# A change to a kernel

A Trainium2 kernel in raw Bass. Each change is traced through the code before it is run; then its result is given, and at the end why.

## The inputs

From the reference program:

~~~python
kernel_name = 'mk_prb_d4_jaxref_r8_e15e8f'
~~~

The reference program's inputs, by name, type and shape:

~~~text
L0_attn_x: float32 [4, 1024, 128]
L0_attn_ln_w: float32 [128]
L0_attn_ln_b: float32 [128]
L0_attn_f_inW: float32 [512, 128]
L0_attn_f_convW: float32 [256, 1, 4]
L0_attn_f_convb: float32 [256]
L0_attn_f_xprojW: float32 [40, 256]
L0_attn_f_dtW: float32 [256, 8]
L0_attn_f_dtb: float32 [256]
L0_attn_f_A_log: float32 [256, 16]
L0_attn_f_Dskip: float32 [256]
L0_attn_f_outW: float32 [128, 256]
L0_attn_b_inW: float32 [512, 128]
L0_attn_b_convW: float32 [256, 1, 4]
L0_attn_b_convb: float32 [256]
L0_attn_b_xprojW: float32 [40, 256]
L0_attn_b_dtW: float32 [256, 8]
L0_attn_b_dtb: float32 [256]
L0_attn_b_A_log: float32 [256, 16]
L0_attn_b_Dskip: float32 [256]
L0_attn_b_outW: float32 [128, 256]
L0_attn_proj_W: float32 [128, 256]
L0_attn_proj_b: float32 [128]
L0_ffn_gate_w: float32 [8, 128]
L0_ffn_gate_b: float32 [8]
L0_ffn_expert_w: float32 [8, 128, 128]
L0_ffn_expert_b: float32 [8, 128]
L1_attn_w_q: float32 [128]
L1_attn_w_k: float32 [128]
L1_attn_w_v: float32 [128]
L1_attn_w_o: float32 [128]
L1_ffn_w1: float32 [8, 512, 128]
L1_ffn_b1: float32 [8, 512]
L1_ffn_w2: float32 [8, 128, 512]
L1_ffn_b2: float32 [8, 128]
L2_attn_W_in: float32 [812, 128]
L2_attn_W_out: float32 [128, 256]
L2_attn_dt_bias: float32 [4]
L2_attn_B_bias: float32 [4, 128]
L2_attn_C_bias: float32 [4, 128]
L2_attn_B_norm_w: float32 [128]
L2_attn_C_norm_w: float32 [128]
L2_attn_D_param: float32 [4]
L2_ffn_weight: float32 [128, 128]
L2_ffn_alpha: float32 [1]
L2_ffn_bias: float32 [128]
L3_attn_W_qkv: float32 [128, 384]
L3_attn_b_qkv: float32 [384]
L3_attn_W_out: float32 [128, 128]
L3_attn_b_out: float32 [128]
L3_ffn_router_w: float32 [8, 128]
L3_ffn_w1: float32 [8, 512, 128]
L3_ffn_b1: float32 [8, 512]
L3_ffn_w2: float32 [8, 128, 512]
L3_ffn_b2: float32 [8, 128]
~~~

## The kernel

This version passes the check below. Parts that the changes do not touch are left out, as marked.

~~~python
import itertools
from contextlib import ExitStack
import numpy as np
import concourse.bass as bass
from concourse import mybir
from concourse.alu_op_type import AluOpType as ALU
ACT = mybir.ActivationFunctionType
F32 = mybir.dt.float32
BF16 = mybir.dt.bfloat16
AX_X = mybir.AxisListType.X
ds = bass.ds
P = 128
B, S, D = 4, 1024, 128
TOK = B * S
NT = TOK // P
CH = 512
# ... lines 17 to 21 left out
        self.sem = k.sem(name)
# ... lines 23 to 26 left out
    def at(self, n):
        return n + (self.base + 1)
# ... lines 29 to 32 left out
        self.sem, self.base = k.step_sems[engine], k.step_base[engine]
# ... lines 34 to 51 left out
    def at(self, name, *rounds):
        off, strides = self.pos[name]
        assert len(rounds) == len(strides), name
        v = self.base + off + 1
        for r, s in zip(rounds, strides):
            v = r * s + v
        return v
    def done(self, ins, name):
        self.emitted.append(name)
        assert self.order[:len(self.emitted)] == self.emitted, (name, self.order[len(self.emitted) - 1])
        ins.then_inc(self.sem, 1)
# ... lines 63 to 72 left out
    def sem(self, name):
        return self.ctx.enter_context(self.nc.semaphore(name))
    def sb(self, name, shape, dt=F32, ctx=None):
        return (ctx or self.ctx).enter_context(self.nc.sbuf_tensor(name, shape, dt))
def when(eng, steps, name, *rounds):
    eng.wait_ge(steps.sem, steps.at(name, *rounds))
# ... lines 79 to 83 left out
        self.sem, self.next = k.sem(name), 0
    def seed(self, eng):
        eng.sem_inc(self.sem, self.lead * len(self.names))
    def at(self, name, n):
        return n * len(self.names) + (self.lead * len(self.names) + self.names.index(name) + 1)
    def done(self, ins, name):
        assert self.names[self.next] == name, (self.names[self.next], name)
        self.next = (self.next + 1) % len(self.names)
        ins.then_inc(self.sem, 1)
SMALL = 12
def load_stage(k):
    nc, ins = k.nc, k.ins
    k.x_tm = k.sb("x_tm", [P, NT, D])
    k.xnT = k.sb("xnT", [P, TOK])
    k.ident = k.sb("ident", [P, P])
# ... lines 99 to 101 left out
    k.ps = k.ctx.enter_context(nc.psum_tensor("ps", [P, 8, CH], F32))
    k.s_load, k.s_x = k.sem("s_load"), [k.sem(f"s_x{g}") for g in range(NT // 4)]
    steps = Steps(k, "pool", ["ones", "one", "eps", "halfpi", "zero"])
    with nc.Block() as block:
        @block.sync
        def _(sp):
            x = ins["x"].rearrange("b (j p) d -> p (b j) d", p=P)
            for g, loaded in enumerate(k.s_x):
                sp.dma_start(k.x_tm[:, g * 4:g * 4 + 4, :], x[:, g * 4:g * 4 + 4, :]).then_inc(loaded, 16)
                if g == 0:
                    sp.dma_start(k.ident[:], ins["ident"]).then_inc(k.s_load, 16)
# ... lines 113 to 131 left out
def norm_stage(k, tag, src, keep=None, loads=None):
    nc = k.nc
    with ExitStack() as ctx:
# ... lines 135 to 145 left out
        with nc.Block() as block:
# ... lines 147 to 188 left out
            def _(pe):
                with pe.Fori(0, rounds) as i:
                    for u in range(2):
                        when(pe, V, f"xn{u}", i)
                        when(pe, A, f"xnT{u}", i - 1)
                        for t in range(4):
                            ins = pe.transpose(k.ps[:, u, t * P:(t + 1) * P], xn[:, u, t, :], k.ident[:])
                        T.done(ins, f"tr{u}")
            if keep is not None:
                @block.gpsimd
                def _(pool):
                    with pool.Fori(0, rounds) as i:
                        for u in range(2):
                            when(pool, V, f"xn{u}", i)
                            hold(k, pool)
                            tiles = ds(i * 8 + u * 4, 4)
                            G.done(pool.tensor_copy(keep[:, tiles, :], xn[:, u, :, :]), f"keep{u}")
        for s in (V, A, T, G):
            s.close()
DI, NS, RANK, CONV = 2 * D, 16, D // 16, 4
HALF = DI // P
PAD = CONV - 1
ROW = S + 2 * PAD
NT_S = S // CH
# ... lines 213 to 219 stand in the diff
    def at(self, name, i):
        return i * len(self.names) + self.names.index(name) + 1
    def done(self, ins, name, i):
        self.count += 1
        assert self.count == self.at(name, i), (name, i)
        ins.then_inc(self.sem, 1)
def mamba_weights(k, ctx, E):
    ins = k.ins
    sb = lambda x, shape, dt=F32: k.sb("m_" + x, shape, dt, ctx=ctx)
    W = {"inz": sb("inw_z", [P, 2, DI]), "wk": E["wk"],
         "xw": sb("xprojw", [P, 2, HALF, 2 * NS + RANK]), "dtw": sb("dtw", [2 * NS + RANK, 2, DI]),
         "col": sb("col", [P, 2, 3, HALF]), "An": sb("A", [P, 2, HALF, NS]), "pw": sb("projw", [P, 2, D]),
         "hC": sb("hC", [P, NBUF, HALF, CH]), "loaded": k.sem("m_weights")}
    W["inx"], W["outw"] = (W["hC"][:, NBUF - 1, c, :].rearrange("p (d n) -> p d n", d=2) for c in range(HALF))
    flat3 = lambda x: x.rearrange("p c n -> p (c n)")
    E["gate"], E["hot"] = (flat3(W["hC"][:, n])[:, 0:c * NT * NE] for n, c in ((0, 1), (1, 2)))
    E["work"], E["m"] = flat3(W["hC"][:, 0])[:, NT * NE:3 * NT * NE], flat3(W["hC"][:, 1])[:, 2 * NT * NE:2 * NT * NE + 3 * NT]
# ... lines 237 to 239 left out
    at = 2 * NT * NE + 3 * NT
    for name, size in (("grow", NT), ("shift", NT), ("gw", NE), ("gb", NE), ("iota", NE)):
        E[name] = flat3(W["hC"][:, 1])[:, at:at + size]
# ... lines 243 to 256 left out
RESIDUAL = 6
# ... lines 258 to 263 left out
def front_stage(k, pad, W, loads, E, gating, rest):
    nc, ins = k.nc, k.ins
    with ExitStack() as ctx:
        sb = lambda x, shape, dt=F32: k.sb("f0_" + x, shape, dt, ctx=ctx)
        ln = sb("ln", [P, 2])
        stats, tmp = sb("stats", [P, NT, 6]), sb("tmp", [P, 6, NT])
        mean, rstd, again, both = (sb(x, [P, NT]) for x in ("mean", "rstd", "rstd_again", "rstd_both"))
        grow, shift = E["grow"], E["shift"]
        rows = sb("rows", [P, 4, 4, D])
        parts, first = NT // 4, 2
# ... lines 274 to 286 left out
        with nc.Block() as block:
# ... lines 288 to 303 left out
            def _(dve):
# ... lines 305 to 332 left out
                def normalize(n):
# ... lines 334 to 336 left out
                    scale = both if kind == "a" else rstd
# ... lines 338 to 375 left out
            def _(act):
# ... lines 377 to 382 left out
                def evacuate(n):
# ... lines 384 to 386 left out
                    if kind == "a":
                        b, t = divmod(g * CH, S)
                        t = act.activation(pad[:, b * ROW + PAD + t:b * ROW + PAD + t + CH], bank, ACT.Identity,
                                           scale=ln[:, 0:1], bias=ln[:, 1:2])
# ... lines 391 to 401 left out
            def _(pool):
                def residual(g):
                    when(pool, V, f"w{g}b")
                    G.done(add_normalized(k, pool, E, g), f"res{g}")
                ends = pad[:].rearrange("p (b r) -> p b r", b=B)
                G.done(pool.memset(ends[:, :, 0:PAD], 0.0), "ends0")
                G.done(pool.memset(ends[:, :, ROW - PAD:], 0.0), "ends1")
                for h in range(2):
# ... lines 410 to 413 left out
                    if h == 0:
                        when(pool, G, "shift0")
                        for g in range(first):
                            residual(g)
                when(pool, G, "shift1")
                for g in range(first, RESIDUAL):
                    residual(g)
        for s in (V, A, T, G):
            s.close()
def mamba_stage(k, pad, W, E):
    nc, ins = k.nc, k.ins
    with ExitStack() as ctx:
        sb = lambda x, shape, dt=F32: k.sb("m_" + x, shape, dt, ctx=ctx)
        inz, wk, xw, dtw, col, An, pw = (W[x] for x in ("inz", "wk", "xw", "dtw", "col", "An", "pw"))
        inx, outw, hC = (W[x] for x in ("inx", "outw", "hC"))
        wc = sb("wc", [P, 2, HALF, D])
        diag = sb("diag", [P, 2, HALF, P])
        u, zs = sb("u", [P, 2, HALF, S]), sb("zs", [P, 2, HALF, S])
        delta, du = sb("delta", [P, 2, HALF, S]), sb("du", [P, 2, HALF, S])
# ... lines 433 to 443 stand in the diff
        s_C = [k.sem(f"m_rowC{x}") for x in range(4)]
        TOP = Steps(k, "dve", top2_names("g") + ["both", "cnt"])
        G_FRONT = Steps(k, "pool", [f"res{g}" for g in range(RESIDUAL, NT // 4)])
        setup_pe, setup_act, setup_dve = k.sem("m_setup_pe"), k.sem("m_setup_act"), k.sem("m_setup_dve")
        CT = [f"{c}{t}" for c in range(HALF) for t in range(NT_S)]
        PE_PREP = Marks(k, "m_pe_prep", [f"xc{x}" for x in CT] + ["xdb0", "xdb1"] + [f"dt{x}" for x in CT]
                        + [f"z{x}" for x in CT])
        PE_SKIP = Marks(k, "m_pe_skip", ["D0", "D1"])
        PE_OUT = Marks(k, "m_pe_out", ["out0", "out1"])
# ... lines 453 to 462 stand in the diff
        def parts(n):
            return n // STEPS0, n // NS % NT_S, n % NS
        def pool_steps(n):
            return n // NS * len(POOL_STATES) + sum(s < n % NS for s in POOL_STATES)
        def weighed(n):
            if n % NS in POOL_STATES:
                return hc_pool, pool_steps(n) + 1
            return hc_dve, n - pool_steps(n) + 1
        def sums_to(n):
            s = n % NS
            return n + 1 + (s in POOL_STATES) - (s - 1 in POOL_STATES)
# ... lines 474 to 479 stand in the diff
                def store(i):
                    sp.wait_ge(A_PREP.sem, A_PREP.at("xdb1", i))
                    sp.dma_start(bc[i], xdb[0:2 * NS, :]).then_inc(s_store, 16)
                store(0)
                for n in range(NST):
                    i, x, s = parts(n)
                    if n % STEPS0 == 0:
                        sp.wait_ge(s_store, 16 * (i + 1))
                    if n >= 4:
# ... lines 489 to 498 stand in the diff
                    if n == B * STEPS0:
                        sp.wait_ge(PE_PREP.sem, PE_PREP.at("xc11", B - 1))
                        sp.dma_start(E["ew"], ins["L0f_expertT"]).then_inc(E["experts"], 16)
                sp.wait_ge(E["experts"], 16)
                for x in range(4):
                    sp.wait_ge(s_B[x], 16 * NST // 4)
                    sp.wait_ge(s_C[x], 16 * NST // 4)
            @block.tensor
            def _(pe):
                for d in range(2):
                    for c in range(HALF):
                        mm = pe.matmul(ps[:, bankP, (d * HALF + c) * P:(d * HALF + c + 1) * P],
                                       outw[:, d, c * P:c * P + P], pw[:, d, :], start=True, stop=True)
                mm.then_inc(setup_pe, 1)
                pe.wait_ge(setup_dve, 6)
                pe.wait_ge(setup_act, 2)
                reader = [None, None]
                def take(bank, sem, count):
                    if reader[bank]:
                        pe.wait_ge(*reader[bank])
                    reader[bank] = (sem, count)
                    return ps[:, bankP + bank, :]
                def conv(i, c, t):
                    d, b = ITEMS[i]
                    o = take(1 - t, A_PREP.sem, A_PREP.at(f"u{c}{t}", i))
# ... lines 524 to 528 left out
                def low(i, t):
                    d = ITEMS[i][0]
                    pe.wait_ge(A_PREP.sem, A_PREP.at("u11", i))
                    o = take(1 - t, A_PREP.sem, A_PREP.at(f"xdb{t}", i))
# ... lines 533 to 536 left out
                def step_size(i, c, t):
                    d = ITEMS[i][0]
                    pe.wait_ge(A_PREP.sem, A_PREP.at(f"xdb{t}", i))
                    o = take(1 - t, A_PREP.sem, A_PREP.at(f"abs{c}{t}", i))
                    PE_PREP.done(pe.matmul(o, dtw[2 * NS:, d, c * P:c * P + P], xdb[2 * NS:, t * CH:t * CH + CH],
                                           start=True, stop=True), f"dt{c}{t}", i)
                def gate(i, c, t):
                    d, b = ITEMS[i]
                    o = take(t, A_PREP.sem, A_PREP.at(f"z{c}{t}", i))
# ... lines 546 to 548 left out
                def skip(i, x):
                    d = ITEMS[i][0]
                    pe.wait_ge(A_PREP.sem, A_PREP.at("u11", i))
                    if (i, x) > (0, 0):
                        pe.wait_ge(V_LATE.sem, V_LATE.at("g0", i) if x else V_LATE.at("g1", i - 1))
                    for c in range(HALF):
                        mm = pe.matmul(ps[:, bankY + c, :], diag[:, d, c, :], u[:, i % 2, c, chunk(i, x)],
                                       start=True, stop=False)
                    PE_SKIP.done(mm, f"D{x}", i)
                def add_up(n):
                    pe.wait_ge(*weighed(n))
                    for c in range(HALF):
                        mm = pe.matmul(ps[:, bankY + c, :], k.ident[:], hC[:, n % NBUF, c, :],
                                       start=False, stop=n % NS == NS - 1)
                    mm.then_inc(summed, 1)
# ... lines 564 to 575 stand in the diff
                        conv(0, c, t)
                for t in range(NT_S):
                    low(0, t)
                for c in range(HALF):
                    for t in range(NT_S):
                        step_size(0, c, t)
                for c in range(HALF):
                    for t in range(NT_S):
                        gate(0, c, t)
                for n in range(NST):
                    i, x, s = parts(n)
                    q = n % STEPS0
# ... lines 588 to 593 left out
                    if i + 1 < N:
# ... lines 595 to 610 left out
            def _(act):
                act.activation(An[:], An[:], ACT.Exp).then_inc(setup_act, 1)
                act.wait_ge(setup_pe, 1)
                act.copy(wc[:].rearrange("p d c n -> p (d c n)"), ps[:, bankP, :]).then_inc(setup_act, 1)
                def inputs(i, c):
                    d = ITEMS[i][0]
                    for t in range(NT_S):
                        act.wait_ge(PE_PREP.sem, PE_PREP.at(f"xc{c}{t}", i))
                        if c == 0 and t == 0 and i >= 2:
                            act.wait_ge(G_PREP.sem, G_PREP.at("du1", i - 2))
                            act.wait_ge(PE_SKIP.sem, PE_SKIP.at("D1", i - 2))
                        A_PREP.done(act.activation(u[:, i % 2, c, t * CH:t * CH + CH], ps[:, bankP + 1 - t, :], ACT.Silu,
                                                   bias=col[:, d, 0, c:c + 1]), f"u{c}{t}", i)
                def rows(i):
                    for t in range(NT_S):
# ... lines 626 to 629 left out
                        A_PREP.done(act.copy(xdb[:, t * CH:t * CH + CH], ps[0:2 * NS + RANK, bankP + 1 - t, :]), f"xdb{t}", i)
                def step_parts(i, c):
                    d = ITEMS[i][0]
                    for t in range(NT_S):
                        cols = slice(t * CH, t * CH + CH)
                        act.wait_ge(PE_PREP.sem, PE_PREP.at(f"dt{c}{t}", i))
                        if c == 0 and t == 0 and i >= 1:
# ... lines 637 to 643 stand in the diff
                                                   bias=col[:, d, 1, c:c + 1]), f"abs{c}{t}", i)
                def step_exp(i):
                    act.wait_ge(A_PREP.sem, A_PREP.at("abs11", i))
                    A_PREP.done(act.activation(soft[:], soft[:], ACT.Exp, scale=-1.0), "exp", i)
                def step_log(i):
                    act.wait_ge(A_PREP.sem, A_PREP.at("exp", i))
                    A_PREP.done(act.activation(soft[:], soft[:], ACT.Ln, bias=k.one), "ln", i)
                def gate(i, c):
                    for t in range(NT_S):
                        act.wait_ge(PE_PREP.sem, PE_PREP.at(f"z{c}{t}", i))
                        if c == 0 and t == 0 and i >= 2:
# ... lines 655 to 685 stand in the diff
                step_parts(0, 0)
                step_parts(0, 1)
                step_exp(0)
                step_log(0)
                gate(0, 0)
                gate(0, 1)
                act.wait_ge(setup_dve, 7)
# ... lines 693 to 699 stand in the diff
                        if q == 15:
                            rows(i + 1)
                        if q in (18, 22):
                            step_parts(i + 1, (q - 18) // 4)
                        if q == 23:
                            step_exp(i + 1)
                        if q == 24:
                            step_log(i + 1)
                        if q == 28:
                            gate(i + 1, 0)
                    if q == 1 and i > 0:
# ... lines 711 to 717 stand in the diff
                    cols = chunk(i, x)
                    pool.wait_ge(V_PREP.sem, V_PREP.at(f"delta{x}", i))
                    if x == 0 and i >= 2:
# ... lines 721 to 742 stand in the diff
                    G_FRONT.done(add_normalized(k, pool, E, g), f"res{g}")
                inputs(0, 0)
                for n in range(NST):
                    i, q = divmod(n, STEPS0)
                    product(n)
# ... lines 748 to 751 left out
                    if q == 29 and i + 1 < N:
# ... lines 753 to 755 left out
            def _(dve):
                for d in range(2):
                    dve.tensor_tensor(wk[:, d], wk[:, d], inx[:, d, :].unsqueeze(1).to_broadcast([P, CONV, DI]),
                                      ALU.mult).then_inc(setup_dve, 1)
                    for c in range(HALF):
# ... lines 761 to 767 stand in the diff
                TOP.done(dve.tensor_reduce(E["cnt"][:], E["work"][:, 0].rearrange("p t e -> p e t"), AX_X, ALU.add), "cnt")
                def add_soft(i, x):
                    dve.wait_ge(A_PREP.sem, A_PREP.at("ln", i))
                    cols = chunk(i, x)
                    V_PREP.done(dve.tensor_tensor(delta[:, i % 2, :, cols], delta[:, i % 2, :, cols], soft[:, :, cols], ALU.add),
                                f"delta{x}", i)
                def gate(i, x):
                    dve.wait_ge(summed, step(i, x, NS))
# ... lines 776 to 822 stand in the diff
                        weigh(n)
# ... lines 824 to 830 stand in the diff
    return [f"{tag}_{x}" for x in ("m1", "eq1", "w1", "i1", "hot1", "less", "m2", "eq2", "w2", "i2", "hot2")]
def top2(dve, V, tag, v, work, hot, m, iota):
    wide = lambda x: x.unsqueeze(2).to_broadcast([P, NT, NE])
    iotas = iota.unsqueeze(1).to_broadcast([P, NT, NE])
    steps = iter(top2_names(tag))
# ... lines 836 to 851 left out
    sb = lambda x, shape, dt=F32: k.sb("e0_" + x, shape, dt, ctx=ctx)
# ... lines 853 to 859 left out
def moe0_stage(k, E, loads):
    nc = k.nc
    with ExitStack() as ctx:
        sb = lambda x, shape, dt=F32: k.sb("e0_" + x, shape, dt, ctx=ctx)
        scale, col = sb("scale", [P, NE]), sb("bias", [P, NE])
# ... lines 865 to 868 left out
        half, parts = NT // 2, NT // 4
# ... lines 870 to 885 left out
        with nc.Block() as block:
# ... lines 887 to 923 left out
            def _(dve):
# ... lines 925 to 937 left out
                def residual(i):
                    when(dve, T, f"back{i}")
                    x = k.x_tm[:, i * 4:i * 4 + 4, :]
                    step(dve.tensor_tensor(x, x, k.ps[:, 4 + i % 2, :].rearrange("p (t d) -> p t d", d=D), ALU.add), f"x{i}")
                    for j in range(i * 4, i * 4 + 4):
                        bn = dve.bn_stats(stats[:, j, :], k.x_tm[:, j, :])
                    V.done(bn, f"bn{i}")
# ... lines 945 to 960 left out
                step(dve.tensor_scalar(scale[:], k.ps[:, 6, 0:NE], 1.0 / (2 * TOK), None, ALU.mult), "scale")
# ... lines 962 to 979 left out
            def _(act):
                def relu(i, e):
# ... lines 982 to 985 left out
                    A.done(act.activation(r[:, n % 4, :], k.ps[:, n % 4, :], ACT.Relu, scale=scale[:, e:e + 1],
                                          bias=col[:, e:e + 1]), f"relu{i}{e}")
# ... lines 988 to 1016 left out
HEADS, HD = 16, D // 16
# ... lines 1018 to 1023 left out
def expert_pieces():
    first, last = [], []
# ... lines 1026 to 1043 left out
def layer1_weights(k, ctx):
    ins = k.ins
    sb = lambda x, shape, dt=F32: k.sb("l1_" + x, shape, dt, ctx=ctx)
    W = {"w": sb("w", [P, 4]), "head": sb("head", [P, P]), "w1": sb("w1", [P, NE, DFF]),
# ... lines 1048 to 1061 left out
def layer1_stage(k, W, loads):
    nc = k.nc
    with ExitStack() as ctx:
        sb = lambda x, shape, dt=F32: k.sb("l1_" + x, shape, dt, ctx=ctx)
# ... lines 1066 to 1093 left out
        done = lambda q: [f"sign%d%d" % completed(q)] if completed(q) else []
# ... lines 1095 to 1103 left out
        with nc.Block() as block:
            block.sync(loads)
            @block.vector
            def _(dve):
# ... lines 1108 to 1133 left out
                def bias(e):
# ... lines 1135 to 1204 left out
            def _(pe):
# ... lines 1206 to 1220 left out
                def second(e, b):
# ... lines 1222 to 1256 left out
            def _(act):
                def gelu(e, f):
# ... lines 1259 to 1261 left out
                    A.done(act.activation(h[:, e % NHID, f, :], k.ps[:, bank_h + f % 2, :], ACT.Gelu,
                                          bias=W["b1"][:, e, f:f + 1]), f"gelu{e}{f}")
# ... lines 1264 to 1282 left out
                for e in early:
                    for b in range(B):
                        w = act.activation(rows[:, e, b, :], k.x_tm[:, b * NE + e, :], ACT.Identity, scale=rstd[:, e, b:b + 1],
                                           bias=shift[:, e, b:b + 1])
# ... lines 1287 to 1316 left out
def mamba3_gates_stage(k, L):
    nc = k.nc
    with ExitStack() as ctx:
        sb = lambda x, shape, dt=F32: k.sb("g2_" + x, shape, dt, ctx=ctx)
# ... lines 1321 to 1353 left out
        with nc.Block() as block:
# ... lines 1355 to 1418 left out
            def _(act):
# ... lines 1420 to 1424 left out
                def deviation(u):
                    when(act, V, f"ss{u}")
                    A.done(act.activation(ssq[:, u * 8:u * 8 + 8], ssq[:, u * 8:u * 8 + 8], ACT.Sqrt, scale=1.0 / P,
                                          bias=k.eps), f"std{u}")
# ... lines 1429 to 1478 left out
                step(dve.tensor_scalar(wsum[:, 1:2], k.ps[:, 7, 0:1], 1.0 / (P * P), 0.7, ALU.mult, ALU.mult), "delta")
# ... lines 1480 to 1495 left out
                step(dve.tensor_tensor(t1[:], t1[:], t3[:], ALU.add), "sp")
# ... lines 1497 to 1559 left out
                    pool.tensor_tensor(x, x, L["bias"][:].unsqueeze(1).to_broadcast([P, CPB, D]), ALU.add)
# ... lines 1561 to 1566 left out
def mamba3_chunks_stage(k, L):
    nc = k.nc
    with ExitStack() as ctx:
        sb = lambda x, shape, dt=F32: k.sb("c2_" + x, shape, dt, ctx=ctx)
# ... lines 1571 to 1600 left out
        with nc.Block() as block:
# ... lines 1602 to 1697 left out
            def _(act):
                for stream in (RA, SA):
                    stream.seed(act)
                def step(r, s, b, u):
# ... lines 1702 to 1706 left out
                    if s is not None:
# ... lines 1708 to 1713 left out
                        for hd in range(H2):
                            t = act.activation(wt[:, 1 - u, hd, :], L["strict"][:], ACT.Identity,
                                               scale=L["v"][:, ds(s, 1), hd], bias=L["wdiag"][:, ds(s, 1), hd])
# ... lines 1717 to 1784 left out
def layer2_weights(k, ctx):
    ins, s_w = k.ins, k.sem("s_g2_weights")
    sb = lambda x, shape, dt=F32: k.sb("l2_" + x, shape, dt, ctx=ctx)
    L = {"winT": sb("winT", [P, SM0 + NSM]), "woutT": sb("woutT", [P, 2, D]), "hbias": sb("hbias", [P, 2, H2, P]),
         "bias": sb("bias", [P, D]), "maskneg": sb("maskneg", [P, P]), "strict": sb("strict", [P, P]),
# ... lines 1790 to 1792 left out
    def weights(sp):
        loads = [(L["winT"][:], ins["L2a_winT"]), (L["ternary"][:], ins["L2f_weightT"]),
                 (L["woutT"][:], ins["L2a_woutT"].rearrange("(c p) n -> p c n", p=P)),
                 (L["shift"][:], ins["shift"]), (L["corner"][:], ins["corner"]),
                 (L["maskneg"][:], ins["maskneg"]), (L["strict"][:], ins["strict"]),
                 (L["dt_bias"][:], ins["L2a_dt_bias"].partition_broadcast(P)),
                 (L["D"][:], ins["L2a_D_param"].partition_broadcast(P)),
                 (L["norm_w"][:], ins["L2a_norm_w"].partition_broadcast(P)),
                 (L["hbias"][:], ins["L2a_head_bias"].partition_broadcast(P)),
                 (L["keep"][:], ins["keep"].partition_broadcast(P)),
                 (L["alpha"][:], ins["L2f_alpha"].partition_broadcast(P)),
                 (L["bias"][:], ins["L2f_bias"].partition_broadcast(P))]
        for dst, src in loads:
            sp.dma_start(dst, src).then_inc(s_w, 16)
        sp.wait_ge(s_w, 16 * len(loads))
# ... lines 1808 to 1810 left out
        sb = lambda x, shape, dt=F32: k.sb("l2_" + x, shape, dt, ctx=ctx)
        L.update({x: sb(x, [P, NT, H2]) for x in ("adt", "cum", "wdiag", "v", "wb", "cend")})
        L.update(weff=sb("weff", [P, D]), winD=sb("winD", [P, H2, HP]), zs=sb("zs", [P, 2, TOK]), bc=sb("bc", [P, NT, 2 * P]),
                 sin=sb("sin", [P, NT, H2 * NANG]), cos=sb("cos", [P, NT, H2 * NANG]))
# ... lines 1815 to 1874 left out
    if bb is not None and g in (4, 5) and (bb, g) != (B - 1, 4):
# ... lines 1876 to 1880 left out
    if bb is not None and g in (8, 9) and (bb, g) != (B - 1, 8):
# ... lines 1882 to 1937 left out
def attn3_stage(k, R):
    nc, ins = k.nc, k.ins
    with ExitStack() as ctx:
        sb = lambda x, shape, dt=F32: k.sb("a3_" + x, shape, dt, ctx=ctx)
# ... lines 1942 to 1969 left out
        work, hot, tot, incl, pos, seg, pr, cmp, m3, den, slot, tiles, ends, te = (
# ... lines 1971 to 1990 left out
        masked, max_done, parts = k.sem("a3_masked"), k.sem("a3_max_done"), k.sem("a3_parts")
# ... lines 1992 to 2019 left out
        def bank_free(pe, n):
            i = n - last_two
            if i in (3, 4):
                pe.wait_ge(s_read, s_at["S", NI - 1, len(SU) - 1] + 1)
# ... lines 2024 to 2027 left out
        with nc.Block() as block:
            @block.sync
            def _(sp):
                def store(b, first=0, landed=s_st):
                    for c, M in enumerate((AH, AM, AL)):
                        for n, x in enumerate("qk"):
                            sp.wait_ge(M.sem, M.at(x, b))
                            sp.dma_start(R["qk"][n, b * NG + first:b * NG + NG, c].rearrange("g d h s -> g (d h) s"),
                                         part_of[n][first * P // NG:, c, :]).then_inc(landed[n], 16)
# ... lines 2037 to 2050 left out
                def stacks(c):
# ... lines 2052 to 2062 left out
                    for r in range(2):
                        for row, w in RUNS:
# ... lines 2065 to 2070 left out
                            sp.dma_start(ks[u][rows].rearrange("p h s -> p (h s)"),
                                         kk.unsqueeze(0).to_broadcast([w, HD, 2 * S])).then_inc(s_qk[u], 16)
                def maxima(c):
                    u = c % 4
                    sp.wait_ge(parts, c + 1)
# ... lines 2076 to 2136 left out
            def _(pe):
# ... lines 2138 to 2150 left out
                def route(i):
                    bank = take_s("G")
                    pe.wait_ge(t_read, t_at["N", i] + 1)
# ... lines 2154 to 2188 left out
                def turn_max(c):
                    bank = take_s("Z", c)
                    pe.wait_ge(max_done, c + 1)
                    pe.transpose(k.ps[0:32, bank, 0:P], m[:, c % 2, :], k.ident[:]).then_inc(s_done, 1)
                def scoreT(c, g, i):
# ... lines 2194 to 2201 left out
                    for j, e in enumerate(es):
# ... lines 2203 to 2208 left out
                        for half in range(2 if added else 0):
                            for r in range(2):
                                rows = slice(HROW[r], HROW[r] + 64)
                                mm = pe.matmul(k.ps[:, tbank(n + r), j * w:j * w + P], constsb[rows, 1, half, :],
                                               constsb[rows, 0, half, :], start=False, stop=half == 1,
                                               skip_group_check=True)
                                if j == len(es) - 1 and half == 1:
                                    mm.then_inc(t_done, 1)
                def sums(c, g):
# ... lines 2218 to 2227 left out
                    for hd in range(GH):
                        mm = pe.matmul(k.ps[32 * hd:32 * hd + HD + 1, bankO, CH - w:CH], R["v"][:, c, kt, hd, :],
                                       pT[:, g % 3, hd, 0:w], start=kt == 0, stop=kt * P >= TILES[g][0] * CH,
                                       skip_group_check=True)
# ... lines 2232 to 2268 left out
                def out_project(bb, u):
# ... lines 2270 to 2272 left out
                    for t in range(4):
                        cols = slice(t * P, t * P + P)
                        mm = pe.matmul(k.ps[:, bank, cols], aT[:, u, cols], wo[:], start=True, stop=True,
                                       skip_group_check=True)
# ... lines 2277 to 2288 left out
                pe.wait_ge(t_read, t_at["N", 1] + 1)
# ... lines 2290 to 2345 left out
            def _(act):
                def project(b, part):
                    f = whole(b)
                    if part < 2:
                        n, x = part, "qk"[part]
                        for t in range(2):
# ... lines 2352 to 2357 left out
                            act.activation(f[:, n, t * CH:t * CH + CH], k.ps[:, tbank(u), :], ACT.Identity,
                                           bias=bcol[:, n:n + 1], scale=(float(HD) ** -0.5, 1.0)[n]).then_inc(t_read, 1)
# ... lines 2360 to 2373 left out
                def out(c, half):
# ... lines 2375 to 2377 left out
                    act.copy(oT[:, half, :], k.ps[:, bankO, :]).then_inc(sums_copied, 1)
                def exps(c, g):
                    w = WIDTH[g]
                    for i, (r, es) in enumerate(TU[g]):
# ... lines 2382 to 2388 left out
                        act.activation(dst, src, ACT.Exp).then_inc(t_read, 1)
# ... lines 2390 to 2399 left out
                def deviation(n):
                    when(act, VN, f"var{n}")
                    tiles = slice(0, 8) if n == 0 else slice(8, NT)
                    act.activation(ntmp[:, 5, tiles], ntmp[:, 4, tiles], ACT.Sqrt, bias=k.eps).then_inc(deviations, 1)
# ... lines 2404 to 2409 left out
                def normed_turned(i):
                    n = t_at["N", i]
                    act.wait_ge(t_done, n + 1)
                    act.copy(k.xnT[:, i * CH:i * CH + CH], k.ps[:, tbank(n), :]).then_inc(t_read, 1)
# ... lines 2414 to 2430 left out
                act.activation(pr, pr, ACT.Exp).then_inc(router_exp, 1)
# ... lines 2432 to 2450 left out
            def _(dve):
# ... lines 2452 to 2542 left out
                    step(VS, dve.tensor_tensor_scan(ends, k.ones[:, 0:NE], tiles, 0.0, ALU.mult, ALU.add), "ends")
# ... lines 2544 to 2570 left out
                def turned_max(c):
                    bank = arrived("Z", c)
                    if c >= 2:
                        dve.wait_ge(parts, c - 1)
# ... lines 2575 to 2605 left out
                def residual(bb, u):
                    bank = arrived("Y", bb, u)
                    x = k.x_tm[:, bb * 8 + u * 4:bb * 8 + u * 4 + 4, :].rearrange("p t d -> p (t d)")
                    dve.wait_ge(biased, B)
                    if last.get(bb * 8):
                        dve.wait_ge(*last[bb * 8])
                    dve.tensor_tensor(x, x, k.ps[:, bank, :], ALU.add).then_inc(s_read, 1)
                    last[bb * 8] = (s_read, s_at["Y", bb, u] + 1)
# ... lines 2614 to 2638 left out
                for s in range(SLOTS + 1):
# ... lines 2640 to 2671 left out
                    if first < NI:
                        dve.wait_ge(s_read, s_at["S", first, len(SU) - 1] + 1)
                        if first >= 2:
                            dve.wait_ge(s_done, s_at["Z", first - 2] + 1)
# ... lines 2676 to 2680 left out
            def _(pool):
# ... lines 2682 to 2689 left out
                for n in range(B):
                    x = k.x_tm[:, n * 8:n * 8 + 8, :]
                    pool.tensor_tensor(x, x, bo[:].unsqueeze(1).to_broadcast([P, 8, D]), ALU.add).then_inc(biased, 1)
                n_p = itertools.count(1)
                def split_max(c):
# ... lines 2695 to 2709 left out
                    pool.tensor_copy(mp[:, 2, :], mr[:, 1, :]).then_inc(parts, 1)
# ... lines 2711 to 2726 left out
                for s in range(SLOTS):
                    if 0 <= s - 1 < NI:
                        split_max(s - 1)
                    if s < 2:
                        for i in range(len(SU)):
                            pool.wait_ge(s_read, s_at["S", s, i] + 1)
                            scatter(SPREAD[s][i])
                    if s >= 2:
                        pool.wait_ge(parts, min(s, NI))
# ... lines 2736 to 2753 left out
        sb = lambda x, shape, dt=F32: k.sb("l3_" + x, shape, dt, ctx=ctx)
# ... lines 2755 to 2766 left out
        def weights(sp):
            with k.nc.allow_non_contiguous_dma(reason="two columns"):
                for dst, src in loads:
                    sp.dma_start(dst, src).then_inc(s_w, 16)
        R.update(loads=weights, loaded=s_w, n_loads=len(loads))
# ... lines 2772 to 2861 left out
~~~

## The check

Each version is built for the chip and then run in the instruction-level simulator with its race detector on. The run must end, and the outputs must be finite and agree with the reference within bounds. A version can fail by a data race, a semaphore race, a deadlock, NaN or inf, wrong values, a read of memory that it has not written, or a refusal by the build. The simulator fills memory that was never written with NaN and refuses most reads of bytes that still belong to an earlier tile.

## Change 1, to the kernel above

~~~diff
--- before.py
+++ after.py
@@ -213,7 +213,9 @@
 ITEMS = [(d, b) for d in range(2) for b in range(B)]
 STEPS0 = NT_S * NS
 POOL_STATES = (1, 4, 6, 9, 12)
-NBUF = 4
+NBUF, HBUF = 4, 3
+POOLED = [n for n in range(len(ITEMS) * STEPS0) if n % NS in POOL_STATES]
+RESET, LEAST = 1e25, -1e-20
 class Marks:
     def __init__(self, k, name, names):
         self.sem, self.names, self.count = k.sem(name), names, 0
@@ -433,11 +435,11 @@
         soft = sb("soft", [P, HALF, S])
         xdb = sb("xdb", [2 * NS + RANK, S])
         rowB, rowC = sb("rowB", [P, 4, CH]), sb("rowC", [P, 4, CH])
-        dBx, h = (sb(x, [P, NBUF, HALF, CH]) for x in ("dBx", "h"))
-        carry = sb("carry", [P, NS, HALF])
+        dBx, h = sb("dBx", [P, NBUF, HALF, CH]), sb("h", [P, HBUF, HALF, CH])
+        carry, second = sb("carry", [P, NS, HALF]), sb("second", [P, NS])
         bc = nc.dram_tensor("bc_rows", (len(ITEMS), 2 * NS, S), F32, kind="Internal").ap()
         ps = k.ps
-        bankP, bankA, bankC, bankY = 0, 2, 5, 6
+        bankP, bankA, bankY = 0, 2, 6
         N, NST = len(ITEMS), len(ITEMS) * STEPS0
         s_store = k.sem("m_store")
         s_B = [k.sem(f"m_rowB{x}") for x in range(4)]
@@ -453,10 +455,12 @@
         A_PREP = Marks(k, "m_act_prep", [f"u{x}" for x in CT] + ["xdb0", "xdb1"]
                        + [f"{y}{x}" for x in CT for y in ("relu", "abs")] + ["exp", "ln"] + [f"z{x}" for x in CT])
         V_PREP = Marks(k, "m_dve_prep", ["delta0", "delta1"])
-        G_PREP = Marks(k, "m_pool_prep", ["du0", "du1"])
-        V_LATE = Marks(k, "m_dve_late", ["g0", "x0", "g1", "x1"])
+        G_PREP = Marks(k, "m_pool_prep", ["du0", "reset0", "du1", "reset1"])
+        V_LATE = Marks(k, "m_dve_late", ["g0", "g1"])
+        A_LATE = Marks(k, "m_act_late", ["x0", "x1"])
+        A_SECOND = Marks(k, "m_act_second", ["decay"])
         decayed, scanned, carried = k.sem("m_decayed"), k.sem("m_scanned"), k.sem("m_carried")
-        c_ready, dbx = k.sem("m_c_ready"), k.sem("m_dBx")
+        joined, dbx = k.sem("m_joined"), k.sem("m_dBx")
         hc_dve, hc_pool, summed = k.sem("m_hC_dve"), k.sem("m_hC_pool"), k.sem("m_summed")
         def step(i, x, s):
             return (i * NT_S + x) * NS + s
@@ -474,6 +478,12 @@
         def chunk(i, x):
             t = NT_S - 1 - x if ITEMS[i][0] else x
             return slice(t * CH, t * CH + CH)
+        def ends(i):
+            return (0, 1, CH - 1, 0) if ITEMS[i][0] else (1, 0, 0, CH - 1)
+        def decays(n):
+            return ps[:, bankA + 2 * (n % 2):bankA + 2 * (n % 2) + 2, :]
+        def states(n):
+            return h[:, pool_steps(n) % HBUF] if n % NS in POOL_STATES else decays(n)
         with nc.Block() as block:
             @block.sync
             def _(sp):
@@ -489,10 +499,7 @@
                         sp.wait_ge(dbx, n - 3)
                     sp.dma_start(rowB[:, n % 4, :], bc[i, s, chunk(i, x)].partition_broadcast(P)).then_inc(s_B[n % 4], 16)
                     if n >= 4:
-                        if (n - 4) % NS in POOL_STATES:
-                            sp.wait_ge(hc_pool, pool_steps(n - 4) + 1)
-                        else:
-                            sp.wait_ge(c_ready, n - 4 - pool_steps(n - 4) + 1)
+                        sp.wait_ge(*weighed(n - 4))
                     sp.dma_start(rowC[:, n % 4, :], bc[i, NS + s, chunk(i, x)].partition_broadcast(P)).then_inc(s_C[n % 4], 16)
                     if n % STEPS0 == 21 and i + 1 < N:
                         store(i + 1)
@@ -564,12 +571,19 @@
                 def project(i, x):
                     d = ITEMS[i][0]
                     pe.wait_ge(V_LATE.sem, V_LATE.at(f"g{x}", i))
-                    o = take(1 - x, V_LATE.sem, V_LATE.at(f"x{x}", i))
+                    o = take(1 - x, A_LATE.sem, A_LATE.at(f"x{x}", i))
                     first = chunk(i, x).start
+                    if (i, x) == (0, 0):
+                        when(pe, G_FRONT, f"res{NT // 4 - 1}")
+                    if i >= B:
+                        pe.wait_ge(A_LATE.sem, A_LATE.at("x1", i - B))
+                    tiles = (ITEMS[i][1] * S + first) // P
+                    pe.matmul(o, k.ident[:], k.x_tm[:, tiles:tiles + 4, :].rearrange("p t d -> p (t d)"), start=True,
+                              stop=False, skip_group_check=True)
                     for t in range(4):
                         for c in range(HALF):
                             mm = pe.matmul(o[:, t * P:t * P + P], zs[:, i % 2, c, first + t * P:first + t * P + P],
-                                           wc[:, d, c, :], start=c == 0, stop=c == HALF - 1)
+                                           wc[:, d, c, :], start=False, stop=c == HALF - 1, skip_group_check=True)
                     PE_OUT.done(mm, f"out{x}", i)
                 for c in range(HALF):
                     for t in range(NT_S):
@@ -637,7 +651,7 @@
                             act.wait_ge(V_PREP.sem, V_PREP.at("delta1", i - 1))
                         if c == 0 and t == 0 and i >= 2:
                             act.wait_ge(decayed, step(i - 1, 0, 0) * HALF)
-                            act.wait_ge(G_PREP.sem, G_PREP.at("du1", i - 2))
+                            act.wait_ge(G_PREP.sem, G_PREP.at("reset1", i - 2))
                         A_PREP.done(act.activation(delta[:, i % 2, c, cols], ps[:, bankP + 1 - t, :], ACT.Relu,
                                                    bias=col[:, d, 1, c:c + 1]), f"relu{c}{t}", i)
                         A_PREP.done(act.activation(soft[:, c, cols], ps[:, bankP + 1 - t, :], ACT.Abs,
@@ -655,31 +669,48 @@
                             act.wait_ge(PE_OUT.sem, PE_OUT.at("out1", i - 2))
                         A_PREP.done(act.activation(zs[:, i % 2, c, t * CH:t * CH + CH], ps[:, bankP + t, :], ACT.Silu),
                                     f"z{c}{t}", i)
+                def residual(i, x):
+                    act.wait_ge(PE_OUT.sem, PE_OUT.at(f"out{x}", i))
+                    first = (ITEMS[i][1] * S + chunk(i, x).start) // P
+                    r = k.x_tm[:, first:first + 4, :].rearrange("p t d -> p (t d)")
+                    A_LATE.done(act.copy(r, ps[:, bankP + 1 - x, :]), f"x{x}", i)
+                def second_decay(i):
+                    g, _, begin, _ = ends(i)
+                    act.wait_ge(V_PREP.sem, V_PREP.at("delta1", i))
+                    if i > 0:
+                        act.wait_ge(joined, i * NS)
+                    column = chunk(i, 1).start + begin
+                    A_SECOND.done(act.activation(second[:], An[:, ITEMS[i][0], g, :], ACT.Exp,
+                                                 scale=delta[:, i % 2, g, column:column + 1]), "decay", i)
                 def decay(n):
                     i, x, s = parts(n)
+                    if s == 0:
+                        act.wait_ge(G_PREP.sem, G_PREP.at(f"reset{x}", i))
+                    if n >= 2:
+                        if (n - 2) % NS in POOL_STATES:
+                            act.wait_ge(scanned, n - 1)
+                        else:
+                            act.wait_ge(*weighed(n - 2))
                     for c in range(HALF):
-                        m = n * HALF + c
-                        if s == 0:
-                            act.wait_ge(V_PREP.sem, V_PREP.at(f"delta{x}", i))
-                        if m >= 3:
-                            act.wait_ge(scanned, m - 2)
-                        act.activation(ps[:, bankA + m % 3, :], delta[:, i % 2, c, chunk(i, x)], ACT.Exp,
+                        act.activation(decays(n)[:, c, :], delta[:, i % 2, c, chunk(i, x)], ACT.Exp,
                                        scale=An[:, ITEMS[i][0], c, s:s + 1]).then_inc(decayed, 1)
-                def weights(n):
-                    if n % NS not in POOL_STATES:
-                        act.wait_ge(s_C[n % 4], 16 * (n // 4 + 1))
-                        before = n - pool_steps(n)
-                        if before:
-                            act.wait_ge(hc_dve, before)
-                        act.copy(ps[:, bankC, :], rowC[:, n % 4, :]).then_inc(c_ready, 1)
                 def keep(n):
                     i, x, s = parts(n)
                     if x == 0:
-                        act.wait_ge(scanned, (n + 1) * HALF)
-                        if i > 0 and s == 0:
-                            act.wait_ge(scanned, n * HALF)
-                        end = 0 if ITEMS[i][0] else CH - 1
-                        act.copy(carry[:, s, :], h[:, n % NBUF, :, end]).then_inc(carried, 1)
+                        act.wait_ge(scanned, n + 1)
+                        end = ends(i)[3]
+                        act.copy(carry[:, s, :], states(n)[:, :, end]).then_inc(carried, 1)
+                def join(n):
+                    i, x, s = parts(n)
+                    if x == 1:
+                        g, _, begin, _ = ends(i)
+                        if s == 0:
+                            act.wait_ge(A_SECOND.sem, A_SECOND.at("decay", i))
+                        act.wait_ge(carried, i * NS + s + 1)
+                        act.wait_ge(dbx, n + 1)
+                        first = dBx[:, n % NBUF, g, begin:begin + 1]
+                        act.activation(first, carry[:, s, g:g + 1], ACT.Identity, scale=second[:, s:s + 1],
+                                       bias=first).then_inc(joined, 1)
                 inputs(0, 0)
                 inputs(0, 1)
                 rows(0)
@@ -693,7 +724,14 @@
                 for n in range(NST):
                     i, x, s = parts(n)
                     q = n % STEPS0
+                    if q == 0:
+                        second_decay(i)
                     decay(n)
+                    join(n)
+                    if q == 6 and i > 0:
+                        residual(i - 1, 1)
+                    if q == 25:
+                        residual(i, 0)
                     if i + 1 < N:
                         if q in (7, 12):
                             inputs(i + 1, (q - 7) // 5)
@@ -711,7 +749,7 @@
                         gate(i, 1)
                     if n > 0:
                         keep(n - 1)
-                    weights(n)
+                residual(N - 1, 1)
             @block.gpsimd
             def _(pool):
                 def inputs(i, x):
@@ -721,22 +759,28 @@
                         pool.wait_ge(dbx, step(i - 1, 0, 0))
                     G_PREP.done(pool.tensor_tensor(du[:, i % 2, :, cols], delta[:, i % 2, :, cols], u[:, i % 2, :, cols],
                                                    ALU.mult), f"du{x}", i)
+                    pool.wait_ge(G_PREP.sem, G_PREP.at(f"du{x}", i))
+                    if x == 1:
+                        pool.wait_ge(A_SECOND.sem, A_SECOND.at("decay", i))
+                    g, _, begin, _ = ends(i)
+                    column = cols.start + begin
+                    G_PREP.done(pool.memset(delta[:, i % 2, g, column:column + 1], RESET), f"reset{x}", i)
                 def product(n):
                     i, x, s = parts(n)
                     if s == 0:
                         pool.wait_ge(G_PREP.sem, G_PREP.at(f"du{x}", i))
                     pool.wait_ge(s_B[n % 4], 16 * (n // 4 + 1))
                     if n >= NBUF:
-                        pool.wait_ge(scanned, (n - NBUF + 1) * HALF)
+                        pool.wait_ge(scanned, n - NBUF + 1)
                     pool.tensor_tensor(dBx[:, n % NBUF], du[:, i % 2, :, chunk(i, x)],
                                        rowB[:, n % 4, :].unsqueeze(1).to_broadcast([P, HALF, CH]), ALU.mult).then_inc(dbx, 1)
                 def weigh(n):
                     if n % NS in POOL_STATES:
                         pool.wait_ge(s_C[n % 4], 16 * (n // 4 + 1))
-                        pool.wait_ge(scanned, (n + 1) * HALF)
+                        pool.wait_ge(scanned, n + 1)
                         if n >= NBUF:
                             pool.wait_ge(summed, sums_to(n - NBUF))
-                        pool.tensor_tensor(hC[:, n % NBUF], h[:, n % NBUF],
+                        pool.tensor_tensor(hC[:, n % NBUF], states(n),
                                            rowC[:, n % 4, :].unsqueeze(1).to_broadcast([P, HALF, CH]),
                                            ALU.mult).then_inc(hc_pool, 1)
                 for g in range(RESIDUAL, NT // 4):
@@ -761,7 +805,7 @@
                         dve.tensor_scalar(diag[:, d, c, :], k.ident[:], col[:, d, 2, c:c + 1], None,
                                           ALU.mult).then_inc(setup_dve, 1)
                 dve.wait_ge(setup_act, 1)
-                dve.tensor_scalar(An[:], An[:], -1.0, None, ALU.mult).then_inc(setup_dve, 1)
+                dve.tensor_scalar(An[:], An[:], -1.0, LEAST, ALU.mult, ALU.min).then_inc(setup_dve, 1)
                 top2(dve, TOP, "g", E["gate"], E["work"], E["hot"], E["m"], E["iota"])
                 TOP.done(dve.tensor_tensor(E["work"][:, 0], E["hot"][:, 0], E["hot"][:, 1], ALU.add), "both")
                 when(dve, TOP, "both")
@@ -776,47 +820,36 @@
                     dve.wait_ge(A_PREP.sem, A_PREP.at("z11", i))
                     g = zs[:, i % 2, :, chunk(i, x)]
                     V_LATE.done(dve.tensor_tensor(g, g, ps[:, bankY:bankY + 2, :], ALU.mult), f"g{x}", i)
-                def residual(i, x):
-                    dve.wait_ge(PE_OUT.sem, PE_OUT.at(f"out{x}", i))
-                    if (i, x) == (0, 0):
-                        when(dve, G_FRONT, f"res{NT // 4 - 1}")
-                    first = (ITEMS[i][1] * S + chunk(i, x).start) // P
-                    r = k.x_tm[:, first:first + 4, :].rearrange("p t d -> p (t d)")
-                    V_LATE.done(dve.tensor_tensor(r, r, ps[:, bankP + 1 - x, :], ALU.add), f"x{x}", i)
                 def scan(n):
                     i, x, s = parts(n)
-                    time = (lambda ap: ap[:, ::-1]) if ITEMS[i][0] else (lambda ap: ap)
-                    dve.wait_ge(dbx, n + 1)
-                    if n >= NBUF:
-                        dve.wait_ge(*weighed(n - NBUF))
-                        j, y, t = parts(n - NBUF)
+                    d, f = ITEMS[i][0], ends(i)[1]
+                    time = lambda ap: ap.rearrange("p c t -> p (c t)")[:, ::-1 if d else 1]
+                    if x == 0:
+                        dve.wait_ge(dbx, n + 1)
+                    else:
+                        dve.wait_ge(joined, i * NS + s + 1)
+                    if s in POOL_STATES and pool_steps(n) >= HBUF:
+                        before = POOLED[pool_steps(n) - HBUF]
+                        j, y, t = parts(before)
+                        dve.wait_ge(*weighed(before))
                         if y == 0:
                             dve.wait_ge(carried, j * NS + t + 1)
-                    if x == 1:
-                        dve.wait_ge(carried, i * NS + s + 1)
-                    for c in range(HALF):
-                        m = n * HALF + c
-                        dve.wait_ge(decayed, m + 1)
-                        first = carry[:, s, c:c + 1] if x else 0.0
-                        dve.tensor_tensor_scan(time(h[:, n % NBUF, c, :]), time(ps[:, bankA + m % 3, :]),
-                                               time(dBx[:, n % NBUF, c, :]), first, ALU.mult, ALU.add).then_inc(scanned, 1)
+                    dve.wait_ge(decayed, (n + 1) * HALF)
+                    dve.tensor_tensor_scan(time(states(n)), time(decays(n)), time(dBx[:, n % NBUF]),
+                                           carry[:, s, f:f + 1] if x else 0.0, ALU.mult, ALU.add).then_inc(scanned, 1)
                 def weigh(n):
-                    dve.wait_ge(c_ready, n - pool_steps(n) + 1)
-                    dve.wait_ge(scanned, (n + 1) * HALF)
+                    dve.wait_ge(s_C[n % 4], 16 * (n // 4 + 1))
+                    dve.wait_ge(scanned, n + 1)
                     if n >= NBUF:
                         dve.wait_ge(summed, sums_to(n - NBUF))
-                    dve.tensor_tensor(hC[:, n % NBUF], h[:, n % NBUF],
-                                      ps[:, bankC, :].unsqueeze(1).to_broadcast([P, HALF, CH]), ALU.mult).then_inc(hc_dve, 1)
+                    dve.tensor_tensor(hC[:, n % NBUF], states(n), rowC[:, n % 4, :].unsqueeze(1).to_broadcast([P, HALF, CH]),
+                                      ALU.mult).then_inc(hc_dve, 1)
                 add_soft(0, 0)
                 add_soft(0, 1)
                 for n in range(NST):
                     i, x, s = parts(n)
                     q = n % STEPS0
                     scan(n)
-                    if q == 4 and i > 0:
-                        residual(i - 1, 1)
-                    if q == 24:
-                        residual(i, 0)
                     if q in (25, 26) and i + 1 < N:
                         add_soft(i + 1, q - 25)
                     if s not in POOL_STATES:
@@ -824,7 +857,6 @@
                     if s == 0 and n > 0:
                         gate(*parts(n - 1)[0:2])
                 gate(N - 1, 1)
-                residual(N - 1, 1)
         TOP.close()
         G_FRONT.close()
 def top2_names(tag):
~~~

### Trace

1. Hunks in order.
 - Constants: HBUF 3, POOLED, RESET 1e25, LEAST -1e-20.
 - Buffers: `h` drops to 3 slots, `second` [P,16] is added, and bankC goes.
 - Marks: G_PREP becomes du0, reset0, du1, reset1. V_LATE loses x0 and x1 to A_LATE. A_SECOND and `joined` are new; c_ready goes.
 - Helpers: `ends`, `decays` (banks 2-3 or 4-5 by n%2), and `states` (`h` for pool states, otherwise the decay banks).
 - SP: rowC refill waits on `weighed(n - 4)`.
 - PE: `project` adds x_tm through the identity.
 - ACT: reset1 wait in `step_parts`; new `residual`, `second_decay` and `join`; changed `decay` and `keep`; `weights` removed.
 - Pool: memset of the reset column; scan counts per n.
 - DVE: LEAST in An; one scan over both halves; `weigh` from `states` and rowC; `residual` removed.

2. Does one scan over 1024 elements equal two of 512? Forward, `ends` is (1,0,0,511): half 0 runs first and half 1 begins at element 512. Backward, `[:, ::-1]` starts at half 1, t=511, then half 0, t=511; `ends` (0,1,511,0) agrees. At the boundary delta is 1e25 and An is at most -1e-20, so the exponent is at most -1e5 and Exp gives 0. With An near -16 the product is -1.6e26, still finite. The second half restarts from dBx. For x=1, `join` stores second*carry[g] + dBx there, while `carry[:, s, f:f + 1]` seeds the first half. The values agree.

3. Is delta still original where it must be? Pool forms du, waits on du{x}, and only then executes the memset. For x=1 it also waits for A_SECOND. `second_decay(0)` runs at n=0 after delta1. `decay` at s=0 waits for reset{x}. `step_parts(i)` waits for reset1(i-2) and for the decays of i-2 before overwriting delta. These reads and writes are ordered.

4. Does `join` cycle with anything? At n=16 it waits for carried 1 (keep(0), issued in ACT trip 1) and dbx 17. Product(16) waits for scanned 13. At n=31 it needs carried 16; keep(15) is issued in trip 16. Scan(16) waits for joined 1, and joined implies both dbx and carried. The Pool call of `inputs(i, 1)` stands in lines left out; only `inputs(0, 0)` precedes the loop. No cycle shows in print.

5. Carry and `second` reuse: keep(32) waits for scanned 33, which follows scan(16), which waited for join(16), so both readers of carry[0] are finished. `second_decay(1)` waits for joined 16. Ordered.

6. PE residual: the identity matmul with start=True covers all 512 columns of one bank, and the zs matmuls add with start=False. The Trainium skill's PSUM page says `first_mm` clears the bank's bits and later matmuls add, so no partial sum is lost. x_tm is guarded at (0,0) by G_FRONT and for i=4 by A_LATE x1(0). ACT copies back after PE_OUT. `take` names A_LATE for the next use of the bank. PE may wait until ACT trip 6; decay(6) needs only scanned 5 since state 4 is pooled, and that does not need the blocked PE work. This closes.

7. Operand rules: scan reads decays from PSUM and dBx from SBUF, with an SBUF initial value. DVE `weigh` reads one PSUM tensor and SBUF rowC. Pool `weigh` sees only pool states, whose `states` is `h` in SBUF. Every operand memory is allowed. In place, each scan element is read at the address later written, with no offset overlap. SBUF shrinks by one h slot and gains 64 bytes per partition.

8. h reuse: POOLED starts 1,4,6,9. Scan(9) has pool_steps 3, slot 0, and waits for weighed(1) and carried 2. Both readers of slot 0 are covered.

9. Decay bank reuse: decay(2) writes banks 2-3 and waits for hc_dve 1, which is weigh(0). decay(3) waits for scanned 2, since state 1 is pooled. decay(4) waits for weigh(2). The DVE readers are covered. The other reader is ACT's `keep`: `act.copy(carry[:, s, :], states(n)[:, :, end])`. keep(2) is issued in trip 3, before decay(4) on the same queue, but no semaphore wait covers its completion: `carried` is not awaited by `decay`, and weigh(2) does not depend on keep(2). ScalarE is FIFO by the skill, which gives issue order. Other places in this code do wait on their own engine's reads, for instance `act.wait_ge(joined, i * NS)`. This is a weak point.

10. What orders keep(n) against DVE's weigh(n)? Take n=0, state 0, not pooled: states(0) is banks 2-3. Scan(0) increments `scanned` to 1. DVE then executes `dve.wait_ge(scanned, n + 1)` and reads all of banks 2 and 3 for `tensor_tensor(hC[:, 0], states(n), ...)`. ACT in trip 1 passes decay(1), which writes banks 4-5 and has no n>=2 wait, then reaches keep(0): `act.wait_ge(scanned, n + 1)`, again 1, and reads column 511 of banks 2 and 3. Both are released by the same increment. Neither waits for the other: weigh waits for s_C and scanned, and keep waits for scanned only.

11. Does that matter, both being reads? The Trainium skill's PSUM page says two different engines on one bank and quadrant at once raise PSUM_COLLISION, ScalarE read against VectorE read included, and that colliding readers mostly get wrong data. All 128 partitions are used, so all four quadrants are shared. Before the change `keep` read `h` in SBUF, so no such pair existed there. The pair repeats for the eleven non-pooled states of each x=0 half: n=0,2,3,5 and on to 15 (for example keep(15) in trip 16), and for all eight items. For x=1 `keep` does nothing.

12. Remaining places: DVE gate reads bankY alone. `residual` reads bankP after PE_OUT. Scan and decay on one pair of banks are ordered by `decayed`, `scanned` and `weighed`. rowC refill waits for its last reader. Correction to step 9: scan(4)'s write against keep(2) also leans on ACT's queue order, through decay(4).

13. Weighing: the arithmetic, counts and slots hold. The open faults are the ACT and DVE reads of one PSUM bank pair, released by one increment with nothing between them, and behind that the unguarded overwrite after `keep`. The first exists from n=0. Whether a read-read pair is counted is in doubt; by the stated bank rule it is a conflict. The forecast is a PSUM bank conflict, with a pass remaining quite possible.

Verdict before the run: it fails with a data race (chance of passing: 45 in 100).

### Result

The version failed with a data race.

~~~text
PsumBankConflict: PSUM bank conflict (core 0): Activation READ(ps) and the earlier DVE READ(ps) both use PSUM bank 2, partitions 0-31, and nothing orders them: the earlier instruction is DVE instruction #143 and engine Activation is only synchronized with DVE instructions through #142.
Prior Instruction I-6050 : DVE TensorTensor wait:S[m_scanned]>=1 out=[dt.float32@m_hC_set:[[4096, 128], [1, 1024]]] in=[dt.float32@ps_set+1024:[[4096, 128], [1, 1024]], dt.float32@m_rowC_set:[[2048, 128], [0, 2], [1, 512]]] op=AluOpType.mult  update:S[m_hC_dve]++1
Current Instruction I-3039 : ACT TensorCopy wait:S[m_scanned]>=1 out=[dt.float32@m_carry_set:[[32, 128], [1, 2]]] in=[dt.float32@ps_set+1535:[[4096, 128], [512, 2]]]  update:S[m_carried]++1
~~~

## Trying a fix

Steps 10 and 11 found this: DVE #143 is weigh(0), reading from ps+1024; the Activation copy at ps+1535 is keep(0); both wait only for m_scanned>=1. keep needs m_hC_dve too, and step 9's overwrite needs m_carried.

~~~diff
--- before.py
+++ after.py
@@ -692,4 +692,7 @@
                         else:
                             act.wait_ge(*weighed(n - 2))
+                            j, y, t = parts(n - 2)
+                            if y == 0:
+                                act.wait_ge(carried, j * NS + t + 1)
                     for c in range(HALF):
                         act.activation(decays(n)[:, c, :], delta[:, i % 2, c, chunk(i, x)], ACT.Exp,
@@ -699,4 +702,6 @@
                     if x == 0:
                         act.wait_ge(scanned, n + 1)
+                        if s not in POOL_STATES:
+                            act.wait_ge(*weighed(n))
                         end = ends(i)[3]
                         act.copy(carry[:, s, :], states(n)[:, :, end]).then_inc(carried, 1)
~~~

Each PSUM `keep` now follows the DVE `weigh` of its state, and `decay` follows that `keep`. No new cycle should arise: `decay(n + 1)` already waits for `weighed(n - 1)`, directly after `keep(n - 1)` when x is 0, and `carried` comes from an earlier ACT instruction. Counts and space stay the same. The remaining risk is a second fault, in left-out lines or among the new PSUM and reset hazards, that this conflict hid. Chance of passing: 83 in 100.

The patched version passed the check.

The run confirms the patch: each non-pooled `keep` follows its `weigh`, and `decay` follows that `keep`. The patched version was not run on a chip. It cures the fault and gives up the overlap of copy and weighing. "needs m_carried" is not proven: no run tested that hunk alone. "both wait only for m_scanned>=1" is too strong: weigh(0) also waits for `s_C`, which puts no order between it and keep(0). In `keep`, `act.wait_ge(scanned, n + 1)` is now redundant for non-pooled states.

## Why change 1 failed

The rule comes from the message and also from the Trainium skill's PSUM page: two engines may not use one bank and quadrant unordered, and a read against a read counts. Before the change both readers took `h` in SBUF, where no bank rule applies.

On a chip, the skill page reports an error status and mostly wrong data for ScalarE and VectorE reads that overlap in one bank and quadrant. All 128 partitions are shared and both reads start from one increment, so harm is real whenever they overlap; not run.

The trace in hindsight. The deciding steps are 10 and 11. The result settles step 13's doubt whether two reads count; they do.

Step 12 is false: "scan(4)'s write against keep(2)". State 4 is in POOL_STATES, so scan(4) writes `h`, slot 1; the overwrite of banks 2 and 3 is decay(4).

Step 9's weak point, keep(2) against decay(4), is real as a missing wait and is closed in the patched version by the `carried` wait; whether it fails alone is not run. Step 4 rested on left-out Pool calls of `inputs`, and step 2's An near -16 is a guess. Step 6's trip 6 and scanned 5 can only be counts within an item: `residual(i - 1, 1)` needs i > 0, so it first runs at n=38, where `decay` waits for scanned 37. That this does not need the blocked PE work rests on left-out PE lines.

To carry over. When a buffer moves from SBUF into PSUM, list every engine that uses its banks: reads by two engines with nothing to order them were harmless in SBUF but need an order between them in one bank and quadrant, even at disjoint columns.
